# A change to a kernel

A Trainium2 kernel in Tile. Each change is traced through the code before it is run; then its result is given, and at the end why.

## The inputs

From the reference program:

~~~python
kernel_name = 'mk_gnn_resnorm_d1_gnn_r16_0762b3'
~~~

The reference program's inputs, by name, type and shape:

~~~text
x: float32 [512, 768]
src: int32 [16896]
dst: int32 [16896]
L0_gnn_W1: float32 [768, 6144]
L0_gnn_a_src1: float32 [8, 768]
L0_gnn_a_dst1: float32 [8, 768]
L0_gnn_b1: float32 [6144]
L0_gnn_W2: float32 [6144, 768]
L0_gnn_a_src2: float32 [1, 768]
L0_gnn_a_dst2: float32 [1, 768]
L0_gnn_b2: float32 [768]
~~~

## The kernel

This version passes the check below. Parts that the changes do not touch are left out, as marked.

~~~python
from contextlib import ExitStack
import concourse.bass as bass
import concourse.tile as tile
from concourse import mybir
from concourse._compat import with_exitstack
from concourse.masks import make_identity
F32 = mybir.dt.float32
F16 = mybir.dt.float16
BF16 = mybir.dt.bfloat16
I32 = mybir.dt.int32
U16 = mybir.dt.uint16
AF = mybir.ActivationFunctionType
ALU = mybir.AluOpType
AX = mybir.AxisListType
NEG_SLOPE = 0.2
EPS_DEN = 1e-16
EPS_LN = 1e-5
NO_EDGE = -1e30
TINY = 1e-18
def kernel_body(tc: tile.TileContext, *args):
    with ExitStack() as ctx:
        flags = ctx.enter_context(tc.tile_pool(name="flags", bufs=1))
        ctx.enter_context(tc.manual_schedule())
        flag = flags.tile([1, 1], I32, name="flag")
        again = gat_pass(tc, flag, *args)
        with tc.If(again != 0, label="again"):
            gat_pass(tc, None, *args)
# ... lines 28 to 44 left out
):
    nc = tc.nc
    P = 128
    N, D = x.shape
    H = a_src1.shape[0]
    E = src.shape[0]
    NT = N // P
    DC = D // P
    HALF = D // 2
    EC = E // P
    EH = EC // 2
    HK = DC // 2
    HN = N // 2
    SQ = 32
    L, R = slice(0, HALF), slice(HALF, D)
    assert N == NT * P and NT == 4 and D == DC * P and E == EC * P and EC == 2 * EH and EH <= P
    assert N <= 512 and HALF <= 512 and DC == 2 * HK
    const = ctx.enter_context(tc.tile_pool(name="const", bufs=1))
    keep = ctx.enter_context(tc.tile_pool(name="keep", bufs=1))
    wpool = ctx.enter_context(tc.tile_pool(name="weights", bufs=1))
    hpool = ctx.enter_context(tc.tile_pool(name="hpool", bufs=2))
    small = ctx.enter_context(tc.tile_pool(name="small", bufs=4))
    qpool = ctx.enter_context(tc.tile_pool(name="qpool", bufs=4))
    drows = ctx.enter_context(tc.tile_pool(name="drows", bufs=2, space=bass.MemoryType.DRAM))
    xdram = ctx.enter_context(tc.tile_pool(name="xdram", bufs=1, space=bass.MemoryType.DRAM))
    counting = ExitStack()
    ohp = counting.enter_context(tc.tile_pool(name="onehot", bufs=1))
    tr = ctx.enter_context(tc.tile_pool(name="tr", bufs=2, space=bass.MemoryType.PSUM))
    bc = ctx.enter_context(tc.tile_pool(name="bc", bufs=1, space=bass.MemoryType.PSUM))
    mm = counting.enter_context(tc.tile_pool(name="mm0", bufs=3, space=bass.MemoryType.PSUM))
    held = counting.enter_context(tc.tile_pool(name="held", bufs=2, space=bass.MemoryType.PSUM))
    def row_bcast(ap_row):
        return bass.AP(tensor=ap_row.tensor, offset=ap_row.offset, ap=[[0, P], [1, D]])
    idx_i = ohp.tile([EH, 2, 2, P], I32, name="idx_i")
    for j, v in enumerate((dst, src)):
        nc.sync.dma_start(idx_i[:, j], v.rearrange("(r c p) -> c r p", p=P, c=EH))
    def load_x():
        t_ = hpool.tile([P, NT, D], F32, name="hs")
        for t in range(NT):
            nc.sync.dma_start(t_[:, t, :], x[t * P:(t + 1) * P, :])
        return t_
    W1, W2, A = {}, {}, {}
    def load_w(W, h, slot, m):
        t1 = w1_halves[1] if slot == "w1" else wpool.tile([P, HK, HALF], F32, name=f"{slot}t1")
        upper = m[:HK * P, :].rearrange("(k p) d -> p k d", p=P)
        nc.sync.dma_start(t1, upper[:, :, L])
        nc.gpsimd.dma_start(t1, upper[:, :, R], accum_op=ALU.add)
        rows_ = w1_rows if slot == "w1" else wpool.tile([P, DC, D], F32, name=f"{slot}r")
# ... lines 93 to 95 left out
        def rest():
            nc.gpsimd.dma_start(W[h][0][:, :, R], m[HK * P:, R].rearrange("(k p) d -> p k d", p=P),
                                accum_op=ALU.add)
        return rest
    TH = 2 * P
    def third(rows_, k, n):
        return rows_[:, 2 * k:2 * k + 2, n * TH:(n + 1) * TH]
    def square(t_, j):
        return t_[:, j * 2 * TH:(j + 1) * 2 * TH].rearrange("p (k n) -> p k n", k=2)
    CHUNKS = {"w1": ((0, 3), (2, 5), (1, 4)), "w2": ((0, 1), (2, 3), (4, 5))}
    def add_up(o, i):
        nc.gpsimd.dma_start(o, i, accum_op=ALU.add)
    def thirds_of(m, slot, flat, rows_):
        chunks = CHUNKS[slot]
        def part(k, n):
            lo, hi = chunks[k]
            return m[lo * P:(hi + 1) * P, n * TH:(n + 1) * TH].rearrange("(k p) d -> p k d", p=P)[:, ::hi - lo]
        def load_rows(k):
            for j, c in enumerate(chunks[k]):
                nc.sync.dma_start(rows_[:, 2 * k + j, :], m[c * P:(c + 1) * P, :])
        def load_pairs():
            pair_ = flat(1)
            for j, (p, k0, k1, n) in enumerate((("P13", 0, 2, 2), ("P12", 0, 1, 0))):
                B_[p] = square(pair_, j)
                nc.sync.dma_start(B_[p], part(k0, n))
                add_up(B_[p], part(k1, n))
        def load_four(*names):
            four = flat(4)
            for j, p in enumerate(("P11", "P10")):
                B_[p] = square(four, j)
                if p in names:
                    nc.sync.dma_start(B_[p], part(0, 1))
            add_up(B_["P11"], part(1, 1))
        raw = {(k, n): third(rows_, k, n) for k in range(3) for n in range(3)}
        B_ = dict(P8=raw[0, 2], P9=raw[0, 0], P5=raw[0, 1], P14=raw[2, 1], P4=raw[2, 0], P0=raw[1, 2], P3=raw[2, 2],
                  P7=raw[1, 0], P1=raw[1, 1])
        def op(o, a, b, how):
            def do():
                if o in ("P6", "P2"):
                    B_[o] = square(flat(2), ("P6", "P2").index(o))
                nc.vector.tensor_tensor(B_[o], B_[a], B_[b], op=how)
            return do
# ... lines 138 to 141 left out
    def load_thirds(h):
        tiles = {}
        def flat(j):
            if j not in tiles:
                tiles[j] = wpool.tile([P, HK, HALF], F32, name=f"w2t{j}").rearrange("p k n -> p (k n)")
            return tiles[j]
        rows_ = wpool.tile([P, DC, D], F32, name="w2r")
# ... lines 149 to 156 left out
    def load_second(h):
        B_, part, load_rows, load_pairs, load_four, ops = thirds_of(w2[h * D:(h + 1) * D, :], "w1", w1_sums.get, w1_rows)
        def load_rest():
            load_rows(2)
            add_up(B_["P14"], part(0, 1))
            load_rows(1)
            add_up(B_["P1"], part(1, 2))
            add_up(B_["P0"], B_["P12"])
            load_four("P11", "P10")
            add_up(B_["P10"], B_["P1"])
        ops["P7"] = lambda: add_up(B_["P7"], B_["P6"])
        return B_, ops, load_pairs, lambda: load_rows(0), load_rest
    def load_w1(h, slot="w2"):
        return load_w(W1, h, slot, w1[:, h * D:(h + 1) * D])
    def load_w2(h, slot):
        return load_w(W2, h, slot, w2[h * D:(h + 1) * D, :])
    def load_a(h, a_s, a_d):
        A[h] = []
        for name, a in (("a_s", a_s), ("a_d", a_d)):
            v = wpool.tile([P, D], F32, name=name)
            nc.sync.dma_start(v, row_bcast(a))
            A[h].append(v)
    x_sb = hpool.tile([P, NT, D], F32, name="hs")
    w1_rows = wpool.tile([P, DC, D], F32, name="w1r")
    w1_halves = {j: wpool.tile([P, HK, HALF], F32, name=f"w1t{j}") for j in (1, 2, 4)}
    w1_sums = {j: t_.rearrange("p k n -> p (k n)") for j, t_ in w1_halves.items()}
    W1[0] = [w1_rows[:, :HK], w1_rows[:, HK:]]
    def block(m, r, cols):
        return m[r * HK * P:(r + 1) * HK * P, cols].rearrange("(k p) d -> p k d", p=P)
# ... lines 186 to 196 left out
    b1_rows = ohp.tile([H * DC, P], F32, name="b1_rows")
# ... lines 198 to 201 left out
    def sums_by_dma(W_, m, slot):
        lo_, hi_, t1_ = W_
        t2, t4 = (w1_halves[j] if slot == "w1" else wpool.tile([P, HK, HALF], F32, name=f"{slot}t{j}") for j in (2, 4))
        for t_, cols in ((t2, R), (t4, L)):
            nc.sync.dma_start(t_, block(m, 1, cols))
        additions = [lambda: nc.gpsimd.dma_start(t2, t1_, accum_op=ALU.add),
                     lambda: nc.gpsimd.dma_start(t4, t2, accum_op=ALU.add)]
        return dict(P1=lo_[:, :, L], P2=hi_[:, :, L], P3=hi_[:, :, R], P4=t4, P5=t1_, P6=t2,
                    P7=lo_[:, :, R]), additions
    B0, additions0 = sums_by_dma(W1[0], w1_0, "w1")
    load_a(0, a_src1[0], a_dst1[0])
    zeros = ohp.tile([P, 512], BF16, name="zeros")
    nc.vector.memset(zeros, 0.0)
    idle = bc.tile([P, 512], F32, name="bc")
    def keep_warm(n):
        for _ in range(n):
            nc.tensor.matmul(idle, zeros[:, :P], zeros, start=True, stop=True)
    keep_warm(7)
    nodes = ohp.tile([P, N], F16, name="nodes")
    nc.gpsimd.iota(nodes, pattern=[[1, N]], base=0, channel_multiplier=0,
                   allow_small_or_imprecise_dtypes=True)
    ident = const.tile([P, P], F32, name="ident")
    make_identity(nc, ident)
    eps_ln = const.tile([P, 1], F32, name="eps_ln")
    nc.vector.memset(eps_ln, EPS_LN)
    ones = const.tile([P, 1], F32, name="ones")
    nc.vector.memset(ones, 1.0)
    picks = const.tile([P, 2], F32, name="picks")
# ... lines 230 to 232 left out
    far = const.tile([P, 1], F32, name="far")
    nc.vector.memset(far, -NO_EDGE)
    tiny = const.tile([P, 1], F32, name="tiny")
    nc.vector.memset(tiny, TINY)
    wide = keep.tile([P, 2, SQ], F32, name="wide")
    nc.vector.memset(wide, 0.0)
    xT = keep.tile([P, DC, N], F32, name="xT")
    def turn_x(t, r):
        ps = mm.tile([P, 512], F32, name="mm")
        for k in range(HK):
            nc.tensor.transpose(ps[:, k * P:(k + 1) * P], x_sb[:, t, (r * HK + k) * P:(r * HK + k + 1) * P], ident)
        nc.scalar.copy(xT[:, r * HK:(r + 1) * HK, t * P:(t + 1) * P],
                       ps[:, :HALF].rearrange("p (k n) -> p k n", n=P))
    general = flag is None
    idx_f = ohp.tile([EH, 2, 2, P], F32, name="idx_f")
    if general:
        nc.vector.tensor_copy(idx_f, idx_i)
        idx = ohp.tile([P, 2, EC], F32, name="idx")
        psi = tr.tile([P, 512], F32, name="tr")
        for j in range(2):
            for r in range(2):
                nc.tensor.transpose(psi[:, (2 * j + r) * EH:(2 * j + r + 1) * EH], idx_f[:, j, r, :],
                                    ident[:EH, :EH])
        nc.vector.tensor_copy(idx, psi[:, :2 * EC].rearrange("p (j c) -> p j c", j=2))
    else:
        B = 32
        blocks = []
        for c in range(EC):
            m = (c + 0.5) * P * N / E
            b = int(m // B)
            slack = 2 + 16 * (m / N * (1 - m / N)) ** 0.5
            lo, hi = b - (m - b * B < slack), b + ((b + 1) * B - m < slack)
            blocks.append(range(max(lo, 0), min(hi, N // B - 1) + 1))
        assert max(map(len, blocks)) <= 2
        QC = EC // NT
        QW = QC + QC % 2
        base = ohp.tile([P, 2, EC], F32, name="base")
        rel = ohp.tile([P, 2, NT, QW], F16, name="rel")
        for k in range(2):
            firsts = [b[k] if k < len(b) else None for b in blocks]
            lo = 0
            while lo < EC:
                hi = lo + 1
                while hi < EC and firsts[hi] == firsts[lo]:
                    hi += 1
                nc.gpsimd.memset(base[:, k, lo:hi], float(2 * N if firsts[lo] is None else firsts[lo] * B))
                lo = hi
        if QW > QC:
            nc.gpsimd.memset(rel[:, :, :, QC:], -1.0)
        offsets = ohp.tile([P, B, 2, QW], F16, name="offsets")
        nc.vector.tensor_copy(offsets.rearrange("p b k c -> p b (k c)"),
                              nodes[:, :B].unsqueeze(2).to_broadcast([P, B, 2 * QW]))
        nc.vector.tensor_copy(idx_f, idx_i)
        turn_x(0, 0)
        turn_x(1, 0)
        psi = tr.tile([P, 512], F32, name="tr")
        for j in range(2):
            for r in range(2):
                nc.tensor.transpose(psi[:, j * EC + r * EH:j * EC + (r + 1) * EH], idx_f[:, j, r, :], ident[:EH, :EH])
        nc.vector.tensor_tensor(rel[:, :, :, :QC],
                                psi[:, :EC].rearrange("p (q c) -> p q c", c=QC).unsqueeze(1).to_broadcast([P, 2, NT, QC]),
                                base.rearrange("p k (q c) -> p k q c", c=QC), op=ALU.subtract)
        idx = ohp.tile([P, EC], F32, name="idx")
        nc.vector.tensor_copy(idx, psi[:, EC:2 * EC])
    cnt = keep.tile([P, NT, N], F32, name="cnt")
    absent = keep.tile([P, NT, N], BF16, name="absent")
    xS = keep.tile([P, 3, HK, HN], F32, name="xS")
    scr = keep.tile([P, D], BF16, name="scr")
    V = keep.tile([P, DC, 2], F32, name="V")
    V2 = keep.tile([P, DC], F32, name="V2")
    al2 = keep.tile([P, 2, NT], F32, name="al2")
    own2 = keep.tile([P, NT], F32, name="own2")
    def left(aT, s):
        a11, a12 = aT[:, :HK, :HN], aT[:, HK:, :HN]
        a21, a22 = aT[:, :HK, HN:], aT[:, HK:, HN:]
        tt = nc.vector.tensor_tensor
        return dict(P1=a11, P2=a12, P3=s[:, 2], P4=a22, P5=s[:, 0], P6=s[:, 1], P7=a21), [
            lambda: tt(s[:, 0], a21, a22, op=ALU.subtract),
            lambda: tt(s[:, 1], s[:, 0], a11, op=ALU.subtract),
            lambda: tt(a21, a11, a21, op=ALU.subtract),
            lambda: tt(s[:, 2], a12, s[:, 1], op=ALU.add),
        ]
    def right(W_, slot):
        lo, hi, t1 = W_
        b11, t3, b21, b22 = lo[:, :, L], lo[:, :, R], hi[:, :, L], hi[:, :, R]
        t2, t4 = (w1_halves[j] if slot == "w1" else wpool.tile([P, HK, HALF], F32, name=f"{slot}t{j}") for j in (2, 4))
        tt = nc.vector.tensor_tensor
        return dict(P1=b11, P2=b21, P3=b22, P4=t4, P5=t1, P6=t2, P7=t3), [
            lambda: tt(t2, t1, b22, op=ALU.add),
            lambda: tt(t4, t2, b21, op=ALU.add),
        ]
    def product(ps, A_, B_, p, i, start, between=None):
        for k in range(HK):
            if between and k == HK - 1:
                between()
            nc.tensor.matmul(ps[:, :HALF], A_[p][:, k, i * P:(i + 1) * P], B_[p][:, k, :],
                             start=start and k == 0, stop=k == HK - 1, skip_group_check=True)
    HS, AL, BC = {}, {}, {}
    def new_alpha(h):
        AL[h] = (wide[:, h % 2, :NT], small.tile([P, NT], F32, name="al_d"))
    def half_logits(h, t):
        return [lambda al=al, a=a, sign=sign: nc.vector.scalar_tensor_tensor(
            scr, HS[h][:, t, :], sign, a, op0=ALU.mult, op1=ALU.mult, accum_out=al[:, t:t + 1])
            for al, a, sign in zip(AL[h], A[h], (1.0, -1.0))]
    def logits(h, feats, t):
        for al, a, sign in zip(AL[h], A[h], (1.0, -1.0)):
            nc.vector.scalar_tensor_tensor(scr, feats[:, t, :], sign, a, op0=ALU.mult,
                                           op1=ALU.mult, accum_out=al[:, t:t + 1])
    def projection(h, XA, B_):
        HS[h] = hpool.tile([P, NT, D], F32, name="hs")
        new_alpha(h)
        return by_halves(HS[h], XA, B_)
    def by_halves(hs, XA, B_):
        bank = {}
        tt = nc.vector.tensor_tensor
        def pair(p, i, start, empty):
            def multiply():
                if start:
                    bank[i] = mm.tile([P, 512], F32, name="mm")
                product(bank[i], XA, B_, p, i, start)
            return multiply, lambda: empty(i, bank[i][:, :HALF])
        steps = [
            ("P1", True, lambda i, ps: nc.scalar.copy(hs[:, 2 + i, L], ps)),
            ("P2", False, lambda i, ps: nc.scalar.copy(hs[:, i, L], ps)),
            ("P6", True, lambda i, ps: tt(hs[:, i, R], hs[:, 2 + i, L], ps, op=ALU.add)),
            ("P7", True, lambda i, ps: tt(hs[:, 2 + i, R], hs[:, i, R], ps, op=ALU.add)),
            ("P4", False, lambda i, ps: tt(hs[:, 2 + i, L], hs[:, i, R], ps, op=ALU.add)),
# ... lines 360 to 363 left out
    STEPS = dict(P8=("a", (1, 2), 1.0), P13=("x", (1, 2), -1.0), P9=("b", (1, 0), 1.0), P2=("y", (0, 0), 1.0),
# ... lines 365 to 367 left out
    def by_thirds(dest, A_, B_, order, fresh, by_dma=()):
        bank, begun, free = {}, set(), list(passed)
        def out(o):
            return dest[:, 2 * o[0]:2 * o[0] + 2, o[1] * TH:(o[1] + 1) * TH]
        def step(p):
# ... lines 373 to 375 left out
            def multiply(between=None):
                first = chain not in bank
                if first:
                    bank[chain] = mm.tile([P, 512], F32, name="mm")
                for i in range(2):
                    for k in range(2):
                        if between and i == k == 1:
                            between()
                        nc.tensor.matmul(bank[chain][:, i * TH:(i + 1) * TH], A_[p][:, k, i * P:(i + 1) * P], B_[p][:, k, :],
                                         start=first and i == k == 0, stop=k == 1, skip_group_check=True)
            def empty():
                ps = bank[chain].rearrange("p (i n) -> p i n", i=2)
                if copied:
                    nc.scalar.activation(out(o), ps, AF.Copy, scale=sign)
                elif p in by_dma:
                    free.append(free.pop(0))
                    part = free[-1].rearrange("p (i n) -> p i n", i=2)
                    nc.scalar.activation(part, ps, AF.Copy, scale=sign)
                    nc.gpsimd.dma_start(out(o), part, accum_op=ALU.add)
                else:
                    nc.vector.tensor_tensor(out(o), out(o), ps, op=ALU.add if sign > 0 else ALU.subtract)
            return multiply, empty
        return [step(p) for p in order]
    def project_by_thirds(h, A_, B_):
        HS[h] = hpool.tile([P, NT, D], F32, name="hs")
        new_alpha(h)
        return by_thirds(HS[h], A_, B_, ("P8", "P13", "P9", "P2", "P4", "P12", "P6", "P0", "P1", "P10", "P5", "P14", "P11", "P7", "P3"),
                         True)
    def second_by_thirds(h, A_, B_):
        return by_thirds(h2, A_, B_, ("P13", "P2", "P8", "P4", "P12", "P9", "P6", "P0", "P1", "P14", "P10", "P5", "P11", "P7", "P3"),
                         False, ("P13", "P2", "P8", "P0", "P7", "P3") if h + 2 < H else ("P13", "P2", "P8", "P0"))
    def second(A_, B_):
        bank = {}
        def pair(p, i, start, acc, new):
            def multiply(between=None):
                if start:
                    bank[i] = mm.tile([P, 512], F32, name="mm")
                product(bank[i], A_, B_, p, i, start, between)
            def empty():
                a, ps = acc(i), bank[i][:, :HALF]
                if new:
                    nc.scalar.copy(a, ps)
                else:
                    nc.vector.tensor_tensor(a, a, ps, op=ALU.subtract if p == "P7" else ALU.add)
            return multiply, empty
        steps = [
            ("P1", True, lambda i: u2[:, i, :], True),
            ("P2", False, lambda i: h2[:, i, L], False),
# ... lines 424 to 428 left out
        ]
        return [pair(p, i, *rest) for p, *rest in steps for i in range(2)]
    def weight_sums():
        nc.vector.tensor_tensor(W1[0][2], W1[0][0][:, :, L], W1[0][0][:, :, R], op=ALU.add)
        additions0[0]()
        nc.gpsimd.dma_start(W1[0][0][:, :, R], block(w1_0, 1, R), accum_op=ALU.add)
        additions0[1]()
        load_w1(1, "w2")()
        B_, additions1 = sums_by_dma(W1[1], w1[:, D:2 * D], "w2")
        for f in additions1:
            f()
        return B_
    b1T = const.tile([P, H * DC], F32, name="b1T")
    nb1T = const.tile([P, H * DC], F32, name="nb1T")
    def counted(t, ps):
        nc.scalar.copy(cnt[:, t, :], ps[:, :N])
        nc.scalar.activation(absent[:, t, :], ps[:, :N], AF.Relu, bias=far, scale=NO_EDGE)
    deferred = []
    def counted_by_steps(t, ps):
        steps = ohp.tile([P, N + 1], F32, name="steps")
        nc.scalar.activation(steps[:, 1:], ps[:, :N], AF.Copy, scale=0.5)
        nc.scalar.activation(steps[:, :1], ps[:, N - 1:N], AF.Copy, scale=-0.5)
        nc.vector.tensor_tensor(cnt[:, t, :], steps[:, 1:], steps[:, :N], op=ALU.subtract)
        deferred.append(lambda: nc.scalar.activation(absent[:, t, :], cnt[:, t, :], AF.Relu, bias=far, scale=NO_EDGE))
    def first_projection(h, XA, B_, between):
        HS[h] = hs = hpool.tile([P, NT, D], F32, name="hs")
        new_alpha(h)
        bank = {}
        def step(p, over, i, out, op):
            def multiply():
                if over is None:
                    bank[p, i] = (held if p == "P1" else mm).tile([P, 512], F32, name="held" if p == "P1" else "mm")
                else:
                    bank[p, i] = bank[over, i]
                product(bank[p, i], XA, B_, p, i, over is None)
            def empty():
                ps, o = bank[p, i][:, :HALF], out(i)
                if op is None:
                    nc.scalar.copy(o, ps)
                else:
                    nc.vector.tensor_tensor(o, o, ps, op=op)
            return multiply, empty, op is not None
        steps = [
            ("P1", None, lambda i: hs[:, i, L], None),
            ("P2", None, lambda i: hs[:, i, L], ALU.add),
            ("P5", None, lambda i: hs[:, 2 + i, R], None),
            ("P3", "P5", lambda i: hs[:, i, R], None),
            ("P6", "P1", lambda i: hs[:, i, R], ALU.subtract),
            ("P7", "P1", lambda i: hs[:, 2 + i, R], ALU.subtract),
            ("P4", "P1", lambda i: hs[:, 2 + i, L], None),
        ]
        def firsts():
            for k in range(HK):
                if k == HK - 1:
                    between()
                for i in range(2):
                    if k == 0:
                        bank["P1", i] = held.tile([P, 512], F32, name="held")
                    nc.tensor.matmul(bank["P1", i][:, :HALF], XA["P1"][:, k, i * P:(i + 1) * P], B_["P1"][:, k, :],
                                     start=k == 0, stop=k == HK - 1, skip_group_check=True)
        items = [step(p, over, i, out, op) for p, over, out, op in steps for i in range(2)]
        for i, multiply in enumerate((firsts, lambda: None)):
            items[i] = (multiply, *items[i][1:])
        return items
    def spread(h):
        BC[h] = tr.tile([P, 512], F32, name="tr")
        for t in range(NT):
            nc.tensor.transpose(BC[h][:, t * P:(t + 1) * P],
                                AL[h][0][:, t:t + 1].to_broadcast([P, P]), ident)
    def row_out(h):
        turned = small.tile([P, SQ], F32, name="turned", bufs=1)
        nc.vector.transpose(turned, wide[:, h % 2, :])
        row = drows.tile([NT, P], F32, name="drow")
        for j in range(P // SQ):
            nc.sync.dma_start(row[:, j * SQ:(j + 1) * SQ], turned[j * SQ:j * SQ + NT, :])
        BC[h] = qpool.tile([P, N], F32, name="q")
        r = row[:, :]
        nc.sync.dma_start(BC[h], bass.AP(tensor=r.tensor, offset=r.offset, ap=[[0, P], [1, N]]))
    def lift(h, t):
        q = BC[h] if 0 < h < H and t + 1 == NT else qpool.tile([P, N], F32, name="q")
        nc.scalar.activation(q, BC[h][:, :N], AF.Identity, bias=AL[h][1][:, t:t + 1], scale=-1.0)
        return q
    def leak(q):
        nc.vector.scalar_tensor_tensor(q, q, NEG_SLOPE, q, op0=ALU.mult, op1=ALU.min)
    def rank(q, t):
        nmax = small.tile([P, 1], F32, name="nmax")
        nc.vector.tensor_tensor_reduce(out=q, in0=q, in1=(cnt if folded else absent)[:, t, :], scale=1.0,
                                       scalar=-NO_EDGE / 2 if folded else -NO_EDGE, op0=ALU.add, op1=ALU.min, accum_out=nmax)
        if folded:
            dens[t] = small.tile([P, 1], F32, name="den")
            nc.scalar.activation(q, q, AF.Exp, bias=nmax, scale=-1.0, accum_out=dens[t])
        else:
            nc.scalar.activation(q, q, AF.Exp, bias=nmax, scale=-1.0)
        return q
    folded, dens = [], {}
    def logarithm(tiles):
        nc.scalar.activation(cnt[:, tiles, :], cnt[:, tiles, :], AF.Ln, bias=tiny)
        folded.append(True)
    def fold_count(t):
        nc.vector.tensor_tensor(cnt[:, t, :], absent[:, t, :], cnt[:, t, :], op=ALU.subtract)
    def turn_b1():
        psb = mm.tile([P, 512], F32, name="mm")
        nc.tensor.transpose(psb[:, :H * DC], b1_rows, ident[:H * DC, :H * DC])
        nc.scalar.copy(b1T, psb[:, :H * DC])
        nc.scalar.activation(nb1T, psb[:, :H * DC], AF.Copy, scale=-1.0)
    XA, xsums = left(xT, xS)
    def rest_of_x():
        if not general:
            for t in range(2):
                turn_x(t, 1)
    items = first_projection(0, XA, B0, rest_of_x)
    again = None
    if not general:
        S = 2
        order = {False: [], True: []}
        for g in range(NT):
            rs = [[c for c in range(EC) if int((c + 0.5) * P * N / E) // B == b] for b in range(g * 4, g * 4 + 4)]
            while any(rs):
                order[g == S] += [r.pop(0) for r in rs if r]
        hits = {}
        for b in (b for bs in blocks for b in bs):
            hits[b] = hits.get(b, 0) + 1
        todo = dict(hits)
        cps, done = {}, set()
        od = ohp.tile([P, B, 2, NT, QW], BF16, name="odw", bufs=1)
        def destinations(q_):
            nc.vector.tensor_tensor(od[:, :, :, q_, :], rel[:, :, q_, :].unsqueeze(1).to_broadcast([P, B, 2, QW]),
                                    offsets, op=ALU.is_equal)
        def inside():
            below = ohp.tile([P, 2, NT, QW], F16, name="below")
            nc.vector.tensor_scalar(below, rel, float(B), None, op0=ALU.is_lt)
            nc.vector.scalar_tensor_tensor(below, rel, 0.0, below, op0=ALU.is_ge, op1=ALU.mult, accum_out=found)
        nidx = ohp.tile([P, EC], F32, name="nidx")
        def by_steps(b):
            return b * B // P == S
        hot = {}
        def one_hot(c, steps):
            hot[c, steps] = o = ohp.tile([P, N], BF16, name="os", bufs=32)
            if steps:
                nc.scalar.activation(o, nodes, AF.Sign, bias=nidx[:, c:c + 1])
            else:
                nc.vector.tensor_scalar(o, nodes, idx[:, c:c + 1], None, op0=ALU.is_equal)
        def kinds(batch, steps):
            return [c for c in batch if any(by_steps(b) == steps for b in blocks[c])]
        def sources(chunks, between):
            for j, c in enumerate(chunks):
                if j == len(chunks) // 2:
                    for f in between:
                        f()
                one_hot(c, False)
        queues = [[] for _ in range(0, P, B)]
        def count(batch, rest):
            for c, b in ((c, b) for c in batch for b in blocks[c]):
                queues[b * B % P // B].append((c, b, hot[c, by_steps(b)]))
            while any(queues) and (rest or all(queues) or sum(map(len, queues)) > 3):
                for c, b, h_ in [q_.pop(0) for q_ in queues if q_]:
                    t, r = b * B // P, b * B % P
                    if t not in cps:
                        pool, name = (bc, "bc") if t == S else (tr, "tr")
                        cps[t] = pool.tile([P, 512], F32, name=name)
                    nc.tensor.matmul(cps[t][r:r + B, :N], od[:, :, b - blocks[c][0], c // QC, c % QC], h_,
                                     start=todo[b] == hits[b], stop=todo[b] == 1,
                                     tile_position=(0, r), skip_group_check=True)
                    todo[b] -= 1
            for t in range(NT):
                if t not in done and all(todo[b] == 0 for b in range(t * P // B, (t + 1) * P // B)):
                    (counted_by_steps if t == S else counted)(t, cps[t])
                    done.add(t)
        turns = {3: [(2, 0), (3, 0), (2, 1), (3, 1)]}
        keep_warm(1)
        found = const.tile([P, 1], F32, name="found")
        wholes = len(items)
        s1, s2, s3, s4 = xsums
        def ask():
            nc.vector.tensor_scalar(flag, pst[:1, :1], -1.0, float(E), op0=ALU.mult, op1=ALU.add)
        extra = {0: [inside], 1: [lambda: B1.update(weight_sums()), ask, s1, s2, s4], 3: [s3],
                 5: [lambda: logits(0, HS[0], 0)],
# ... lines 606 to 609 left out
        for ours, theirs in ((16, 0), (8, 8), (8, 8), (12, 4), (12, 4), (12, 4), (13, 3), (14, 2), (4, 0)):
            take = [order[k][:m] for k, m in ((False, ours), (True, theirs))]
            del order[False][:ours], order[True][:theirs]
            batches.append(take[0][:ours // 2] + take[1] + take[0][ours // 2:])
        assert not any(order.values())
        pos, made, quarter, waiting = 0, set(), EC // NT, []
        for n, batch in enumerate(batches):
            for k in sorted({c // quarter for c in batch} - made):
                destinations(k)
                made.add(k)
            if n + 1 < len(batches):
                sources(kinds(batch, False), waiting)
            if n + 2 == len(batches):
                sources(kinds(batches[-1], False), [])
            ahead = kinds(batches[n + 1], True) if n + 1 < len(batches) else []
            items_here = max(wants[n] - pos if n < len(wants) else 0, 1)
            share = len(ahead) // (items_here + 1) if n == 0 else -(-len(ahead) // items_here)
            waiting = []
            for f in extra.pop(n, []):
                f()
            while n < len(wants) and pos < wants[n]:
                if pos == wholes:
                    pairs = projection(1, XA, B1)
                    items += [(m, e, False) for m, e in pairs[:4]]
                multiply, empty, on_vector = items[pos]
                multiply()
                if on_vector:
                    waiting.append(empty)
                else:
                    empty()
                pos += 1
                for t, r in turns.get(pos, []):
                    turn_x(t, r)
                if pos == 1:
                    nc.scalar.activation(nidx, idx, AF.Copy, bias=0.5, scale=-1.0)
                part = 0 if n == 0 and pos == 2 else share
                for c in ahead[:part]:
                    one_hot(c, True)
                del ahead[:part]
            for c in ahead:
                one_hot(c, True)
            if n == 2:
                turn_b1()
            if n + 1 == len(batches):
                spread(0)
                q = [lift(0, t) for t in range(2)]
                for f in deferred:
                    f()
                q += [lift(0, t) for t in range(2, NT)]
# ... lines 659 to 662 left out
            if n == 0:
                pst = mm.tile([P, 512], F32, name="mm")
                nc.tensor.matmul(pst[:1, :1], found, ones, start=True, stop=True)
            if n == 3:
                again = nc.values_load(flag[:1, :1], min_val=0, max_val=E)
            count(batch, n + 1 == len(batches))
        assert not extra and not waiting and pos == len(items) and len(done) == NT
    else:
        for t in range(NT):
            ps = mm.tile([P, 512], F32, name="mm")
            for c in range(EC):
                o1 = ohp.tile([P, P], BF16, name="od", bufs=4)
                o2 = ohp.tile([P, N], BF16, name="os", bufs=32)
                nc.vector.tensor_scalar(o1, nodes[:, t * P:(t + 1) * P], idx[:, 0, c:c + 1], None,
                                        op0=ALU.is_equal)
                nc.vector.tensor_scalar(o2, nodes, idx[:, 1, c:c + 1], None, op0=ALU.is_equal)
                nc.tensor.matmul(ps[:, :N], o1, o2, start=c == 0, stop=c == EC - 1)
            counted(t, ps)
            for r in range(2):
                turn_x(t, r)
# ... lines 683 to 686 left out
        for m, e, _ in items:
# ... lines 688 to 702 left out
    mm = ctx.enter_context(tc.tile_pool(name="mm", bufs=5, space=bass.MemoryType.PSUM))
    late = ctx.enter_context(tc.tile_pool(name="late", bufs=1))
    h2 = late.tile([P, NT, D], F32, name="h2")
    pass_ = late.tile([P, 2, 2 * TH], F32, name="pass")
# ... lines 707 to 709 left out
    gT = late.tile([P, DC, N], F32, name="gT")
    gS = late.tile([P, 3, HK, HN], F32, name="gS")
    PT = late.tile([P, NT, N], F32, name="PT")
    pS = late.tile([P, 3, 2, HN], F32, name="pS")
    work = ctx.enter_context(tc.tile_pool(name="work", bufs=2))
    def weigh(q, t, scale=True):
        if folded:
            den = dens.pop(t)
        else:
            den = small.tile([P, 1], F32, name="den")
            nc.vector.scalar_tensor_tensor(q, q, 1.0, cnt[:, t, :], op0=ALU.mult, op1=ALU.mult,
                                           accum_out=den)
        rden = small.tile([P, 1], F32, name="rden")
# ... lines 723 to 727 left out
    def turn(q, t):
        ps = tr.tile([P, 512], F32, name="tr")
        for s in range(NT):
            nc.tensor.transpose(ps[:, s * P:(s + 1) * P], q[:, s * P:(s + 1) * P], ident)
        nc.scalar.copy(PT[:, :, t * P:(t + 1) * P], ps[:, :N].rearrange("p (s d) -> p s d", d=P))
    parted = {}
    def turn_out(q, t, rden=None):
        if rden is not None:
            nc.scalar.activation(q, q, AF.Copy, scale=rden)
        apart = pS[:, t].rearrange("p k n -> p (k n)") if t < 3 else work.tile([P, N], F32, name="nr")
        apart = apart.bitcast(U16)
        nc.scalar.copy(apart.rearrange("p (h n) -> p h n", h=2), q.bitcast(U16).rearrange("p (n h) -> p h n", h=2))
        parted[t] = work.tile([P, N], F32, name="zr", bufs=3).bitcast(U16)
        nc.sync.dma_start(parted[t].rearrange("p (j d) -> p j d", d=P), apart, transpose=True)
    def turn_in(t):
        nc.scalar.copy(PT.rearrange("p s n -> p (s n)").bitcast(U16).rearrange("p (s n h) -> p s n h", s=NT, h=2)[
            :, :, t * P:(t + 1) * P, :], parted.pop(t).rearrange("p (h s d) -> p s d h", h=2, s=NT))
    def elu(h, c, z, cols, name, spare=None):
        j = h * DC + c
        n = z.shape[-1]
        neg = work.tile([P, n], F32, name=f"n{name}")
        pos = work.tile([P, n], F32, name=f"z{name}", bufs=3 if name == "r" else 2) if spare is None else spare
        nc.scalar.activation(neg, z, AF.Relu, bias=nb1T[:, j:j + 1], scale=-1.0)
        nc.scalar.activation(pos, z, AF.Relu, bias=b1T[:, j:j + 1])
        nc.scalar.activation(neg, neg, AF.Exp, scale=-1.0)
        return lambda: nc.vector.scalar_tensor_tensor(gT[:, c, cols], neg, -1.0, pos, op0=ALU.add, op1=ALU.add)
# ... lines 754 to 768 left out
    def right_sums():
        b11, b12, b21, b22 = PT[:, :2, near], PT[:, :2, far_], PT[:, 2:, near], PT[:, 2:, far_]
        t1, t2, t4 = pS[:, 0], pS[:, 1], pS[:, 2]
        tt = nc.vector.tensor_tensor
        return dict(P1=b11, P2=b21, P3=b22, P4=t4, P5=t1, P6=t2, P7=b12), [
            lambda: tt(t1, b11, b12, op=ALU.add),
            lambda: tt(t2, t1, b22, op=ALU.add),
            lambda: tt(b12, b12, b22, op=ALU.add),
            lambda: tt(t4, t2, b21, op=ALU.add),
        ]
    def mixed(h, A_, B_, fill, ends=()):
        tt = nc.vector.tensor_tensor
        behind = []
        def some(c, j):
            for f in fill[c][j]:
                f()
        for c in range(HK):
            u = work.tile([P, HN], F32, name="u")
            w = work.tile([P, HN], F32, name="w")
            zr = work.tile([P, N], F32, name="zr", bufs=3)
            bank = {}
            def part(p, over=None):
                if over is None:
                    bank[p] = mm.tile([P, 512], F32, name="mm")
                else:
                    bank[p] = bank[over]
                for k in range(2):
                    nc.tensor.matmul(bank[p][:, :HN], A_[p][:, k, c * P:(c + 1) * P], B_[p][:, k, :],
                                     start=over is None and k == 0, stop=k == 1, skip_group_check=True)
                return bank[p][:, :HN]
# ... lines 799 to 816 left out
            def others(c=c, u=u, zr=zr):
                return [elu(h, HK + c, zr, slice(0, N), "r", spare=zr), elu(h, c, u, far_, "l", spare=u)]
            behind = [others]
        return behind[0]()
    def near_first(h, A_, B_, sums, fill):
        tt = nc.vector.tensor_tensor
        banks, us, nears = {}, {}, {}
        def part(c, p, over=None):
            if over is None:
                banks[c, p] = mm.tile([P, 512], F32, name="mm")
            else:
                banks[c, p] = banks[c, over]
            for k in range(2):
                nc.tensor.matmul(banks[c, p][:, :HN], A_[p][:, k, c * P:(c + 1) * P], B_[p][:, k, :],
                                 start=over is None and k == 0, stop=k == 1, skip_group_check=True)
            return banks[c, p][:, :HN]
        def begin(c):
            us[c] = work.tile([P, HN], F32, name="u")
            nc.scalar.copy(us[c], part(c, "P1"))
        def near_half(c):
            nears[c] = elu(h, c, part(c, "P2", "P1"), near, "l")
        def some(c, j):
            for f in fill.get((c, j), ()):
                f()
# ... lines 841 to 847 left out
        for c in range(HK):
            if c == 2:
                begin(c)
            u, w, zr = us[c], work.tile([P, HN], F32, name="w"), work.tile([P, N], F32, name="zr", bufs=3)
# ... lines 852 to 870 left out
            def others(c=c, u=u, zr=zr):
                return [elu(h, HK + c, zr, slice(0, N), "r", spare=zr), elu(h, c, u, far_, "l", spare=u)]
# ... lines 873 to 876 left out
    RELOAD = 5
    stored = xdram.tile([P, RELOAD * 2 * TH], F32, name="xd")
    def x_thirds():
        a = {(i, k): xT[:, 2 * k:2 * k + 2, i * TH:(i + 1) * TH] for i in range(2) for k in range(3)}
        X = dict(P2=a[0, 0], P4=a[1, 2], P0=a[1, 1], P8=a[0, 2], P13=a[0, 1], P9=a[1, 0])
        X.update({p: square(gF, j) for j, p in enumerate(("P7", "P1", "P3", "P14", "P11"))})
        X.update({p: square(xF[:, lo:], 0) for lo, p in ((0, "P10"), (D, "P6"), (D + 2 * TH, "P12"), (D + 4 * TH, "P5"))})
        def op(o, u, v, how):
            return lambda: nc.vector.tensor_tensor(o, u, v, op=how)
        def negative(o, u, v):
            return lambda: nc.vector.scalar_tensor_tensor(o, u, -1.0, v, op0=ALU.mult, op1=ALU.subtract)
        plus, minus = ALU.add, ALU.subtract
# ... lines 889 to 896 left out
    def reload_x():
        nc.sync.dma_start(gF[:, :RELOAD * 2 * TH], stored)
# ... lines 899 to 901 left out
    def give(t):
        turn_out(q[t], t, weigh(q[t], t, scale=False))
# ... lines 904 to 916 left out
    def g_thirds(h):
# ... lines 918 to 920 left out
        G = dict(P2=a[0, 0], P4=a[1, 2], P0=a[1, 1])
# ... lines 922 to 924 left out
        def op(o, u, v, how):
            return lambda: nc.vector.tensor_tensor(G[o], u, v, op=how)
        def negative(o, u, v):
            return lambda: nc.vector.scalar_tensor_tensor(G[o], u, -1.0, v, op0=ALU.mult, op1=ALU.subtract)
        plus, minus = ALU.add, ALU.subtract
# ... lines 930 to 935 left out
    def attended(k):
        b1_, b2_ = (wpool.tile([P, HK, HALF], F32, name=f"w2t{j}").rearrange("p k n -> p (k n)") for j in (2, 4))
        nc.sync.dma_start(b1_[:, :D], w2[(H - 1) * D + k * P:(H - 1) * D + (k + 1) * P, :])
        nc.sync.dma_start(b2_[:, :D], row_bcast(a_src2[0]))
        for b, cols in ((b2_, L), (b1_, R)):
            nc.sync.dma_start(b[:, D:], row_bcast(a_dst2[0])[:, cols])
        def times(cols, a, sign, out):
            return lambda: nc.vector.scalar_tensor_tensor(
                scr[:, cols], b1_[:, cols], sign, a, op0=ALU.mult, op1=ALU.mult, accum_out=out[:, k:k + 1])
        return [times(slice(0, D), b2_[:, :D], 1.0, V[:, :, 0]), times(L, b2_[:, D:], -1.0, V[:, :, 1]),
                times(R, b1_[:, D:], -1.0, V2)]
    behind, in_second, in_third = [], [], {}
    attend = []
    def score(t):
        q[t] = lift(h + 1, t)
    def scored(t):
        leak(q[t])
        rank(q[t], t)
    def out_by_dma(t):
        turn_out(q[t], t, weigh(q[t], t, scale=False))
    def scale(t):
        nc.scalar.activation(q[t], q[t], AF.Copy, scale=weigh(q[t], t, scale=False))
    for h in range(H - 1):
# ... lines 959 to 962 left out
        elif h:
            A[H] = []
            for j, a in ((2, a_src2[0]), (4, a_dst2[0])):
                v = wpool.tile([P, HK, HALF], F32, name=f"w2t{j}").rearrange("p k n -> p (k n)")[:, :D]
# ... lines 967 to 1029 left out
            def of_b(*names):
                return [sums2.pop(p) for p in names if p in sums2]
# ... lines 1032 to 1039 left out
            def sum_up(*names):
                return [gsums[p] for p in names]
            def at(f, *args):
                return [lambda: f(*args)]
# ... lines 1044 to 1059 left out
            def also(n, *what):
                plan[n] = plan.get(n, []) + list(what)
# ... lines 1062 to 1156 left out
    parts = [(h2[:, 2 + i, L], i, ALU.add) for i in range(2)] + [
        (h2[:, j + i, R], i, ALU.subtract) for j in (2, 0) for i in range(2)]
    def fold(parts):
        for part, i, op in parts:
            nc.vector.tensor_tensor(part, part, u2[:, i, :], op=op)
    rows = tr.tile([P, 512], F32, name="tr")
    def add_rows(lhsT, rhs, j, cols, start, stop):
        nc.tensor.matmul(rows[32 * j:32 * j + 2, cols], lhsT, rhs, start=start, stop=stop,
                         tile_position=(0, 32 * j), skip_group_check=True)
    def given(t):
        return [lambda al=al, a=a, sign=sign: nc.vector.scalar_tensor_tensor(
            scr, h2[:, t, :], sign, a, op0=ALU.mult, op1=ALU.mult, accum_out=al[:, t:t + 1])
            for al, a, sign in zip(AL[H], A[H], (1.0, -1.0))]
# ... lines 1170 to 1174 left out
    def run(*fs):
        for f in fs:
            f()
# ... lines 1178 to 1187 left out
    row2 = work.tile([P, N], F32, name="nr")
    nc.scalar.copy(row2, rows[:, :N])
    fold(parts[:2])
    own = tr.tile([P, 512], F32, name="tr")
    def pick():
        BC[H] = bc.tile([P, 512], F32, name="bc")
        nc.tensor.matmul(BC[H][:, :N], picks[:, 0:1].to_broadcast([P, P]), row2, start=True, stop=True)
        for t in range(NT):
            nc.tensor.matmul(own[:, t:t + 1], row2[:, t * P:(t + 1) * P], picks[:, 1:2], start=True, stop=True)
# ... lines 1197 to 1200 left out
    def weighed(t):
        rden[t] = weigh(q[t], t, scale=False)
        turn_out(q[t], t)
# ... lines 1204 to 1227 left out
    if not general:
        tc.mark_branch_hint_location("again", "LikelyTaken", [mybir.EngineType.Activation, mybir.EngineType.DVE, mybir.EngineType.SP])
    def bias(t):
        nc.vector.tensor_tensor(xr[:, t, :], xr[:, t, :], b2_bc, op=ALU.add)
    bias(0)
    y = hpool.tile([P, NT, D], F32, name="hs")
    for t in range(NT):
        edges = (0, HALF, D) if t + 1 < NT else (0, HALF, HALF + 2 * P, D)
        parts = [slice(a, b) for a, b in zip(edges, edges[1:])]
        st = small.tile([P, len(parts), nc.vector.BN_STATS_DIM], F32, name=f"st{len(parts)}")
        for g, cols in enumerate(parts):
            ps = mm.tile([P, 512], F32, name="mm")
# ... lines 1240 to 1249 left out
        mv = small.tile([P, nc.vector.BN_AGGR_DIM], F32, name="mv")
        nc.vector.bn_aggr(mv, st)
        rstd = small.tile([P, 1], F32, name="rstd")
# ... lines 1253 to 1255 left out
        if t + 1 == NT:
            ours = L
            off = small.tile([P, 1], F32, name="off")
# ... lines 1259 to 1264 left out
_INS = ['x', 'src', 'dst', 'L0_gnn_W1', 'L0_gnn_a_src1', 'L0_gnn_a_dst1', 'L0_gnn_b1',
        'L0_gnn_W2', 'L0_gnn_a_src2', 'L0_gnn_a_dst2', 'L0_gnn_b2']
_OUTS = [((512, 768), 'float32')]
def kernel(**inputs):
# ... lines 1269 to 1275 left out
    for name in _INS:
        a = _np.ascontiguousarray(inputs[name])
        arrays[f"in_{name}_dram"] = a
        args.append(nc.dram_tensor(f"in_{name}_dram", a.shape, _mybir.dt.from_np(a.dtype), kind="ExternalInput").ap())
    for i, (shape, dtype) in enumerate(_OUTS):
        dt = _mybir.dt.from_np(_np.dtype(dtype))
        args.append(nc.dram_tensor(f"out_{i}_dram", shape, dt, kind="ExternalOutput").ap())
# ... lines 1283 to 1288 left out
~~~

## The check

Each version is built for the chip and then run in the instruction-level simulator with its race detector on. The run must end, and the outputs must be finite and agree with the reference within bounds. A version can fail by a data race, a semaphore race, a deadlock, NaN or inf, wrong values, a read of memory that it has not written, or a refusal by the build. The simulator fills memory that was never written with NaN and refuses most reads of bytes that still belong to an earlier tile. Tile gives a tile its slot at its first write; tiles of one tag take their slots in the order in which the code first writes them, while other ready work may be reordered; a deadlock over slots is found when the kernel is built.

## Change 1, to the kernel above

~~~diff
--- before.py
+++ after.py
@@ -17,6 +17,8 @@
 EPS_LN = 1e-5
 NO_EDGE = -1e30
 TINY = 1e-18
+DIGIT = 4096.0
+ROUND = 1.5 * 2 ** 23 * DIGIT
 def kernel_body(tc: tile.TileContext, *args):
     with ExitStack() as ctx:
         flags = ctx.enter_context(tc.tile_pool(name="flags", bufs=1))
@@ -294,6 +296,13 @@
                                 base.rearrange("p k (q c) -> p k q c", c=QC), op=ALU.subtract)
         idx = ohp.tile([P, EC], F32, name="idx")
         nc.vector.tensor_copy(idx, psi[:, EC:2 * EC])
+        digits = ohp.tile([P, 2, EC], F32, name="digits")
+        minus = ohp.tile([P, 2, EC], F32, name="minus")
+        fold = ohp.tile([P, EC], F32, name="fold")
+        nc.gpsimd.tensor_scalar(fold, idx, float(HN), -float(HN), op0=ALU.is_ge, op1=ALU.mult)
+        nc.gpsimd.tensor_tensor(digits[:, 0], fold, idx, op=ALU.add)
+        nc.gpsimd.tensor_scalar(digits[:, 1], fold, -(DIGIT - 1) / HN, 1.0, op0=ALU.mult, op1=ALU.add)
+        nc.gpsimd.tensor_scalar(minus, digits, -1.0, None, op0=ALU.mult)
     cnt = keep.tile([P, NT, N], F32, name="cnt")
     absent = keep.tile([P, NT, N], BF16, name="absent")
     xS = keep.tile([P, 3, HK, HN], F32, name="xS")
@@ -444,12 +453,17 @@
         nc.scalar.copy(cnt[:, t, :], ps[:, :N])
         nc.scalar.activation(absent[:, t, :], ps[:, :N], AF.Relu, bias=far, scale=NO_EDGE)
     deferred = []
-    def counted_by_steps(t, ps):
-        steps = ohp.tile([P, N + 1], F32, name="steps")
-        nc.scalar.activation(steps[:, 1:], ps[:, :N], AF.Copy, scale=0.5)
-        nc.scalar.activation(steps[:, :1], ps[:, N - 1:N], AF.Copy, scale=-0.5)
-        nc.vector.tensor_tensor(cnt[:, t, :], steps[:, 1:], steps[:, :N], op=ALU.subtract)
-        deferred.append(lambda: nc.scalar.activation(absent[:, t, :], cnt[:, t, :], AF.Relu, bias=far, scale=NO_EDGE))
+    def counted_in_digits(t, ps):
+        upper = ohp.tile([P, HN], F32, name="upper", bufs=2)
+        nc.vector.tensor_scalar(upper, ps[:, :HN], ROUND, ROUND, op0=ALU.add, op1=ALU.subtract)
+        nc.vector.tensor_tensor(cnt[:, t, :HN], ps[:, :HN], upper, op=ALU.subtract)
+        nc.scalar.activation(cnt[:, t, HN:], upper, AF.Copy, scale=1.0 / DIGIT)
+        def mask():
+            nc.scalar.activation(absent[:, t, :], cnt[:, t, :], AF.Relu, bias=far, scale=NO_EDGE)
+        if t == 2:
+            deferred.append(mask)
+        else:
+            mask()
     def first_projection(h, XA, B_, between):
         HS[h] = hs = hpool.tile([P, NT, D], F32, name="hs")
         new_alpha(h)
@@ -549,6 +563,7 @@
         for b in (b for bs in blocks for b in bs):
             hits[b] = hits.get(b, 0) + 1
         todo = dict(hits)
+        assert max(hits.values()) * P < DIGIT / 2 and (DIGIT + 1) * max(hits.values()) * P < 2 ** 24
         cps, done = {}, set()
         od = ohp.tile([P, B, 2, NT, QW], BF16, name="odw", bufs=1)
         def destinations(q_):
@@ -558,18 +573,18 @@
             below = ohp.tile([P, 2, NT, QW], F16, name="below")
             nc.vector.tensor_scalar(below, rel, float(B), None, op0=ALU.is_lt)
             nc.vector.scalar_tensor_tensor(below, rel, 0.0, below, op0=ALU.is_ge, op1=ALU.mult, accum_out=found)
-        nidx = ohp.tile([P, EC], F32, name="nidx")
-        def by_steps(b):
-            return b * B // P == S
+        by_scalar = set(order[True])
         hot = {}
-        def one_hot(c, steps):
-            hot[c, steps] = o = ohp.tile([P, N], BF16, name="os", bufs=32)
-            if steps:
-                nc.scalar.activation(o, nodes, AF.Sign, bias=nidx[:, c:c + 1])
+        def one_hot(c, _):
+            hot[c] = o = ohp.tile([P, HN], BF16, name="os", bufs=56)
+            if c in by_scalar:
+                nc.scalar.activation(o, nodes[:, :HN], AF.Square, bias=minus[:, 0, c:c + 1])
+                nc.scalar.activation(o, o, AF.Relu, bias=digits[:, 1, c:c + 1], scale=minus[:, 1, c:c + 1])
             else:
-                nc.vector.tensor_scalar(o, nodes, idx[:, c:c + 1], None, op0=ALU.is_equal)
-        def kinds(batch, steps):
-            return [c for c in batch if any(by_steps(b) == steps for b in blocks[c])]
+                nc.vector.tensor_scalar(o, nodes[:, :HN], digits[:, 0, c:c + 1], digits[:, 1, c:c + 1],
+                                        op0=ALU.is_equal, op1=ALU.mult)
+        def kinds(batch, scalar):
+            return [c for c in batch if (c in by_scalar) == scalar]
         def sources(chunks, between):
             for j, c in enumerate(chunks):
                 if j == len(chunks) // 2:
@@ -579,20 +594,20 @@
         queues = [[] for _ in range(0, P, B)]
         def count(batch, rest):
             for c, b in ((c, b) for c in batch for b in blocks[c]):
-                queues[b * B % P // B].append((c, b, hot[c, by_steps(b)]))
+                queues[b * B % P // B].append((c, b, hot[c]))
             while any(queues) and (rest or all(queues) or sum(map(len, queues)) > 3):
                 for c, b, h_ in [q_.pop(0) for q_ in queues if q_]:
                     t, r = b * B // P, b * B % P
                     if t not in cps:
                         pool, name = (bc, "bc") if t == S else (tr, "tr")
                         cps[t] = pool.tile([P, 512], F32, name=name)
-                    nc.tensor.matmul(cps[t][r:r + B, :N], od[:, :, b - blocks[c][0], c // QC, c % QC], h_,
+                    nc.tensor.matmul(cps[t][r:r + B, :HN], od[:, :, b - blocks[c][0], c // QC, c % QC], h_,
                                      start=todo[b] == hits[b], stop=todo[b] == 1,
                                      tile_position=(0, r), skip_group_check=True)
                     todo[b] -= 1
             for t in range(NT):
                 if t not in done and all(todo[b] == 0 for b in range(t * P // B, (t + 1) * P // B)):
-                    (counted_by_steps if t == S else counted)(t, cps[t])
+                    counted_in_digits(t, cps[t])
                     done.add(t)
         turns = {3: [(2, 0), (3, 0), (2, 1), (3, 1)]}
         keep_warm(1)
@@ -640,8 +655,6 @@
                 pos += 1
                 for t, r in turns.get(pos, []):
                     turn_x(t, r)
-                if pos == 1:
-                    nc.scalar.activation(nidx, idx, AF.Copy, bias=0.5, scale=-1.0)
                 part = 0 if n == 0 and pos == 2 else share
                 for c in ahead[:part]:
                     one_hot(c, True)
~~~

### Trace

1. The hunks in order.
 - Constants `DIGIT = 4096.0` and `ROUND = 1.5 * 2 ** 23 * DIGIT` are added.
 - New `ohp` tiles `digits`, `minus` ([P,2,EC]) and `fold` ([P,EC]) are filled by four gpsimd instructions from `idx`.
 - `counted_by_steps` and its tile `steps` go. `counted_in_digits` arrives with `upper` ([P,HN], two slots). It writes `cnt` and `absent` and reads PSUM `ps[:, :HN]`.
 - An assert on `hits` is added.
 - `one_hot` writes [P,HN] in tag `os` (56 slots), keyed by `c` alone. `nidx` and `by_steps` go, and `kinds` splits on `by_scalar`.
 - `count` multiplies into `[:HN]` columns and always calls `counted_in_digits`.
 - The activation that filled `nidx` goes.

2. Sizes. The batch table sums to 16+8+8+12+12+12+13+14+4 = 99 for `ours` and 0+8+8+4+4+4+3+2+0 = 33 for `theirs`. With `assert not any(order.values())` and EC divisible by 4, EC = 132 fits: QC = 33, QW = 34, EH = 66, E = 16896, N = 512, HN = 256. A chunk spans 128·512/16896 = 3.88 nodes.

3. Do the gpsimd values come out right? For `idx` = 300, `is_ge` 256 gives 1, times -256 makes `fold` = -256. `digits[:, 0]` = 44, and `digits[:, 1]` = -256·(-4095/256)+1 = 4096, where 4095/256 is exact in fp32. For `idx` = 10, `fold` is -0, giving digits 10 and 1. `minus` negates both halves, after both are written. All operands are SBUF, so the ban on gpsimd in PSUM does not apply: `idx` was copied out of `psi` by the vector engine. Each instruction stays in its own partitions, and the dependencies run through tracked tiles.

4. Name collisions. `fold` becomes a tile here and `def fold(parts)` rebinds it later; the tile's printed uses all lie in the new lines. `minus` is also bound inside `x_thirds` and `g_thirds`, but as locals there, so `one_hot` still sees the tile. The general pass takes the other branch and calls neither `one_hot` nor `counted_in_digits`; it keeps `counted`.

5. Vector one-hot. `tensor_scalar(o, nodes[:, :HN], digits[:, 0, c:c+1], digits[:, 1, c:c+1], is_equal, mult)` has two [P,1] scalars, both F32; the Trainium skill's VectorE page asks that two such scalars share a dtype. It yields 0 and 1 or 4096, exact in BF16. Node numbers to 255 are exact in F16.

6. Scalar one-hot. Square gives (n-d)², zero only at n = d. BF16 rounding keeps values of 1 and above at 1 or more. The next activation forms `Relu(w - w·o)`: w at o = 0, 0 at o = 1, negative and clipped beyond. Does the in-place second activation run before the first lands? It reads and writes the tile `o` that the first wrote, so the dependency is tracked by Tile. Bias and scale as [128,1] pointers are operands that the ACTIVATE accepts.

7. Does every `hot[c]` exist before `count`? Trip 0: batch 0 has `theirs` 0, and its 16 chunks are written by `sources(kinds(batch, False), waiting)`. Also in trip 0, `ahead` writes the 8 scalar chunks of batch 1, and leftovers are flushed by the second `for c in ahead`. Trip 4: its 12 vector chunks are written in that trip, its 4 scalar chunks in trip 3. Trip 7 also writes the last batch's 4 vector chunks; trip 8 has no scalar ones. A chunk overlapping group 2 and another group now uses one tile for both, since both matmuls take the same encoding. `by_scalar = set(order[True])` copies before the `del` statements.

8. Slots of `os`. Before `count` in trip n there are at most 3 queued matmuls, a batch of about 16, and up to 8 scalar tiles ahead; in trip 7, 4 more vector tiles. That is near 31. A leftover queue front is popped in the next loop, so no tile outlives roughly two batches. The tile 56 writes back always has its last matmul emitted earlier, so 56 slots make no cycle.

9. Space. Tag `os` goes from 32·1024 = 32768 to 56·512 = 28672 bytes per partition. Removed: `steps` 2052 and `nidx` 528. Added: `upper` 2048, `digits` 1056, `minus` 1056, `fold` 528. The sum falls from 35348 to 33360, so this pool does not grow.

10. PSUM counting. Matmuls fill `cps[t][r:r+B, :HN]` for r = 0, 32, 64, 96, all four quadrants of the bank. Columns 256 to 511 are not written, and the readers take only `ps[:, :HN]`. `start` clears its own bank and quadrant, as the skill's PSUM page states, so four groups in four quadrants stay apart. The shared `(0, r)` positions are column tiles, not row tiles.

11. The assert. Slack is at most 10, so block 7 (224 to 256) takes chunk centres from about 214 to 266: 52/3.88 is 13 or 14. Then 14·128 = 1792 < 2048, and 4097·1792 is about 7.34 million < 2^24. Both parts hold, and every integer sum is exact in fp32.

12. Decoding. `ROUND` = 1.5·2^35 has an fp32 spacing of 4096. Adding the sum rounds it to the nearest multiple, and the low digit is below 2048, so no carry or tie appears. Subtracting leaves `upper` = 4096·high. Could a wider intermediate defeat the rounding? The VectorE page gives fp32 internal compute, so op0's result rounds before op1. `cnt` low is then `ps - upper` (one PSUM input, one SBUF) and high is `upper/4096`, both exact.

13. `mask` reads `cnt[:, t, :]` after both halves are written, one by each engine. For t = 2 it is deferred as before, while the others write `absent` at once. The printed `logarithm` overwrites `cnt`, and its dependency is on the same tile; its call sites are left out (lines 967 to 1029). For t other than 2 the mask is emitted at once after `cnt`, so a later Ln is ordered behind its read. For t = 2 the deferred loop runs between the lifts, and the old deferred lambda also read `cnt`, so the required order there is the same.

14. Bank release. The vector engine now does both PSUM reads, in place of the scalar engine. Emission still puts all matmuls of a `count` call first and the evacuation after, and the queue contents are the same (c, b) pairs, so the first-write order of `tr` and `bc` is unaltered. The vector reads wait only on matmuls emitted earlier, so no reverse wait appears. The removed `nidx` activation leaves no printed reader.

15. Forecast: no fault follows from the printed lines. The riskiest new access is the rounding read of `ps[:, :HN]`, closed by the `hits` assert together with `ROUND`'s 4096 spacing. Remaining doubt lies in builder acceptance of the gpsimd `is_ge` form and in the unprinted lines. A pass is the likeliest result.

Verdict before the run: it passes the check (chance of passing: 83 in 100).

### Result

The version passed the check. It also gave the right result on a Trainium2 chip.

## Why change 1 passed

A near version read memory that it had not written, or went out of bounds:

~~~text
RuntimeError: Attempt to read data for sbuf tensor absent_240 (id: 35) accessed memory that's uninitialized
~~~

From that version to this one:

~~~diff
--- before.py
+++ after.py
@@ -459,5 +459,10 @@
         nc.vector.tensor_tensor(cnt[:, t, :HN], ps[:, :HN], upper, op=ALU.subtract)
         nc.scalar.activation(cnt[:, t, HN:], upper, AF.Copy, scale=1.0 / DIGIT)
-        deferred.append(lambda: nc.scalar.activation(absent[:, t, :], cnt[:, t, :], AF.Relu, bias=far, scale=NO_EDGE))
+        def mask():
+            nc.scalar.activation(absent[:, t, :], cnt[:, t, :], AF.Relu, bias=far, scale=NO_EDGE)
+        if t == 2:
+            deferred.append(mask)
+        else:
+            mask()
     def first_projection(h, XA, B_, between):
         HS[h] = hs = hpool.tile([P, NT, D], F32, name="hs")
~~~

The mask for a count tile must be emitted before the attention code reads `absent`. In the last trip `for f in deferred:` runs before `count(batch, n + 1 == len(batches))`, and no printed line runs `deferred` again afterwards. A mask appended by that last `count` is therefore lost.

`order[False]` holds 99 chunks: 33 each for groups 0, 1 and 3, in that order. The last batch takes its final 4, all of group 3, so `t = 3` is counted after the deferred loop. The near version appended every mask, so that of `t = 3` came too late and `absent[:, 3, :]` stayed unwritten. The message names `absent_240` as uninitialized; slice 3 is the likely one, as the message gives no index.

The line `if t == 2:` with `else: mask()` keeps this right: tiles 0, 1 and 3 write `absent` at once. Tile 2 may be deferred because `order[True]` is used up in the trip before the last and group 3's chunks near block 11 come early in its round-robin. That its last queued pairs also drain in time is shown by the pass.

The rule comes from the code's emission order and the message.

The trace in hindsight. The forecast was right. Step 13 came nearest: it noted that t other than 2 masks at once, but tested only the order against the Ln. It did not test whether tile 2 is counted before the deferred loop runs, nor why tile 3 may not be deferred, so the main risk stayed open. Step 8 is false: "That is near 31" adds 8 tiles ahead and 4 extra from different trips; 3 + 16 + 8 = 27 is the largest, and trip 7 gives 3 + 16 + 0 + 4 = 23. Steps 2, 9, 11 and 12 recount correctly. The result settles the doubt about the gpsimd `is_ge` form. Step 13 rested partly on the left-out call sites of the logarithm.

To carry over. When writes are put on a list that a later loop runs once, check for each tile whether its entry is appended before that loop; an entry appended afterwards is never emitted, and its buffer stays unwritten.
